# A change to a kernel

A Trainium2 kernel in Tile for eight cores. Each change is traced through the code before it is run; then its result is given, and at the end why.

## The inputs

From the reference program:

~~~python
kernel_name = 'mk_seq_preln_d1_jaxref_r8_29f8b2'
~~~

The reference program's inputs, by name, type and shape, before any split over the cores:

~~~text
L0_attn_x: bfloat16 [32, 256, 128]
L0_attn_in_proj_w: bfloat16 [512, 128]
L0_attn_conv_w: bfloat16 [256, 256, 4]
L0_attn_conv_b: bfloat16 [256]
L0_attn_dt_w: bfloat16 [256, 256]
L0_attn_dt_b: bfloat16 [256]
L0_attn_A_log: bfloat16 [256, 16]
L0_attn_D: bfloat16 [256]
L0_attn_B_w: bfloat16 [16, 256]
L0_attn_C_w: bfloat16 [16, 256]
L0_attn_out_w: bfloat16 [128, 256]
L0_ffn_sg_w: bfloat16 [256, 128]
L0_ffn_su_w: bfloat16 [256, 128]
L0_ffn_sd_w: bfloat16 [128, 256]
L0_ffn_router_w: bfloat16 [8, 128]
L0_ffn_routing_bias: bfloat16 [8]
L0_ffn_wg: bfloat16 [8, 256, 128]
L0_ffn_wu: bfloat16 [8, 256, 128]
L0_ffn_wd: bfloat16 [8, 128, 256]
~~~

## The kernel

This version passes the check below.

~~~python
import contextlib
import concourse.bass as bass
from concourse import mybir
from concourse.masks import make_identity
F32 = mybir.dt.float32
FR = mybir.dt.float32r
BF = mybir.dt.bfloat16
F16 = mybir.dt.float16
ALU = mybir.AluOpType
ACT = mybir.ActivationFunctionType
ENG = mybir.EngineType
PSUM = bass.MemoryType.PSUM
DRAM = bass.MemoryType.DRAM
GB = (1, 1, 1, 1)
B0 = (0, 1, 2, 3)
NG = len(GB)
S = 256
NS = 16
LOOK = 14
def input_shard_spec():
    return {"L0_attn_x": (("core_a", "core_b", "hbm"), None, None)}
def kernel(tc, ins, outs):
    nc = tc.nc
    out = outs[0]
    g_ = lambda n: ins["L0_attn_" + n]
    f_ = lambda n: ins["L0_ffn_" + n]
    x = g_("x")
    st = contextlib.ExitStack()
    with st:
        cp = st.enter_context(tc.tile_pool(name="const", bufs=1))
        wp = st.enter_context(tc.tile_pool(name="work", bufs=3))
        dp = st.enter_context(tc.tile_pool(name="dram", bufs=1, space=DRAM))
        psy = st.enter_context(tc.tile_pool(name="psy", bufs=1, space=PSUM))
        psb = st.enter_context(tc.tile_pool(name="psb", bufs=3, space=PSUM))
        psa = st.enter_context(tc.tile_pool(name="psa", bufs=1, space=PSUM))
        psm = st.enter_context(tc.tile_pool(name="psm", bufs=3, space=PSUM))
        def ps(name="pm", dt=F32, n=512):
            return psm.tile([128, n], dt, name=name, tag="pm")
        xs = [cp.tile([128, GB[g], 2, 128], BF, name=f"xs{g}") for g in range(NG)]
        def load_x(g):
            nc.sync.dma_start(out=xs[g][:].rearrange("k b p d -> k b (p d)"),
                              in_=x[B0[g]:B0[g] + GB[g]].rearrange("b (k p) d -> k b (p d)", p=2))
        cwb = wp.tile([128, 2, 2, 1024], BF, name="cwb", tag="wb", bufs=1)
        cw = cwb[:, 0]
        win = cp.tile([128, 4, 128], BF, name="win")
        dtw = cp.tile([128, 2, 256], BF, name="dtw")
        bcw = cp.tile([16, 2, 256], BF, name="bcw")
        alog = cp.tile([128, 2, NS], BF, name="alog")
        vec = cp.tile([128, 3, 2], BF, name="vec")
        outw = cp.tile([128, 256], BF, name="outw")
        rwn = cp.tile([8, 128], BF, name="rwn")
        rb = cp.tile([128, 8], BF, name="rb")
        wgT = cp.tile([128, 9, 256], BF, name="wgT")
        wuT = cp.tile([128, 9, 256], BF, name="wuT")
        wdT = cp.tile([128, 2, 9 * 128], BF, name="wdT")
        cwsrc = g_("conv_w")[:, :, :].rearrange("(o p) i k -> p o (i k)", p=128)
        nc.scalar.dma_start(out=cwb[:, 0, 0], in_=cwsrc[:, 0])
        nc.sync.dma_start(out=cwb[:, 0, 1], in_=cwsrc[:, 1])
        nc.scalar.dma_start(out=win[:], in_=g_("in_proj_w")[:, :].rearrange("(o p) d -> p o d", p=128))
        load_x(0)
        nc.scalar.dma_start(out=dtw[:], in_=g_("dt_w")[:, :].rearrange("(o p) i -> p o i", p=128))
        nc.sync.dma_start(out=bcw[:, 0], in_=g_("B_w")[:, :])
        nc.sync.dma_start(out=bcw[:, 1], in_=g_("C_w")[:, :])
        with nc.allow_non_contiguous_dma(reason="small"):
            for i, n in enumerate(("conv_b", "dt_b", "D")):
                nc.gpsimd.dma_start(out=vec[:, i, :], in_=g_(n)[:].rearrange("(o p) -> p o", p=128))
        nc.sync.dma_start(out=alog[:], in_=g_("A_log")[:, :].rearrange("(o p) n -> p o n", p=128))
        def ffn_loads():
            for g in range(1, NG):
                load_x(g)
            nc.sync.dma_start(out=outw[:], in_=g_("out_w")[:, :])
            nc.sync.dma_start(out=rwn[:], in_=f_("router_w")[:, :])
            nc.sync.dma_start(out=rb[:], in_=f_("routing_bias")[:].unsqueeze(0).to_broadcast([128, 8]))
            nc.sync.dma_start_transpose(out=wgT[:, 8], in_=f_("sg_w")[:, :])
            nc.sync.dma_start_transpose(out=wuT[:, 8], in_=f_("su_w")[:, :])
            nc.sync.dma_start_transpose(out=wdT[:, :, 1024:1152], in_=f_("sd_w")[:, :])
            for w_, dst in (("wg", wgT), ("wu", wuT)):
                nc.sync.dma_start_transpose(out=dst[:, 0:8].rearrange("p e i -> p (e i)"), in_=f_(w_)[:, :, :].flatten_outer_dims())
            nc.sync.dma_start_transpose(out=wdT[:, :, 0:1024], in_=f_("wd")[:, :, :].flatten_outer_dims())
        def late_loads():
            yield
            yield
            yield from clear_scratch(1)
            yield from clear_scratch(0)
        idf = cp.tile([128, 128], F32, name="idf")
        make_identity(nc, idf[:])
        idb = cp.tile([128, 128], BF, name="idb")
        idh = cp.tile([128, 128], F16, name="idh")
        idr = cp.tile([128, 128], FR, name="idr")
        nc.vector.tensor_copy(idb[:], idf[:])
        nc.vector.tensor_copy(idr[:], idf[:])
        nc.vector.tensor_copy(idh[:], idf[:])
        ones1 = cp.tile([128, 512], BF, name="ones1")
        nc.vector.memset(ones1[:], 1.0)
        eps1 = cp.tile([128, 128], BF, name="eps1")
        nc.vector.memset(eps1[:], 1e-6 / 128)
        nhalf = cp.tile([128, 4], F32, name="nhalf")
        nc.gpsimd.memset(nhalf[:], -0.5)
        xT = [cp.tile([128, GB[g], S + 4], FR, name=f"xT{g}") for g in range(NG)]
        for g in range(NG):
            nc.gpsimd.memset(xT[g][:].bitcast(F32), 0.0)
        vecf = cp.tile([128, 3, 2], F32, name="vecf")
        nc.vector.tensor_copy(vecf[:], vec[:])
        dtb2 = cp.tile([128, 2], F32, name="dtb2")
        nc.vector.tensor_scalar(out=dtb2[:], in0=vecf[:, 1], scalar1=0.5, scalar2=None, op0=ALU.mult)
        A = cp.tile([128, 2, NS], F32, name="A")
        nc.scalar.activation(A[:], alog[:], ACT.Exp)
        nc.vector.tensor_scalar(out=A[:], in0=A[:], scalar1=-0.5, scalar2=None, op0=ALU.mult)
        diagD = cp.tile([128, 2, 128], FR, name="diagD")
        cwT = cwb[:, 1].rearrange("p a (k o) -> p a k o", k=4)
        Wc = cp.tile([128, 4, 256], FR, name="Wc")
        dtwT = cp.tile([128, 2, 256], FR, name="dtwT")
        wzT = cp.tile([128, 256], FR, name="wzT")
        bT = cp.tile([128, 2, 16], FR, name="bT")
        cT = cp.tile([128, 2, 128], FR, name="cT")
        nc.gpsimd.memset(cT[:].bitcast(F32), 0.0)
        def prep_mamba():
            cwv = cw.rearrange("p o (i k) -> p o i k", k=4)
            for it in range(2):
                pt = ps("pt", BF, 1024)
                for o in range(2):
                    for k in range(4):
                        c = (k * 2 + o) * 128
                        nc.tensor.transpose(pt[:, c:c + 128], cwv[:, o, it * 128:(it + 1) * 128, k], idb[:])
                d = cwT[:, it].rearrange("p k o -> p (k o)")
                nc.scalar.copy(out=d[:, 0:512], in_=pt[:, 0:512])
                nc.vector.tensor_copy(d[:, 512:1024], pt[:, 512:1024])
            for kk in range(2):
                pc = ps()
                for k2 in range(2):
                    k = kk * 2 + k2
                    for it in range(2):
                        nc.tensor.matmul(pc[:, k2 * 256:(k2 + 1) * 256], lhsT=win[:, it, :], rhs=cwT[:, it, k, :],
                                         start=(it == 0), stop=(it == 1))
                d = Wc[:, kk * 2:kk * 2 + 2].rearrange("p k o -> p (k o)")
                if kk == 0:
                    nc.scalar.copy(out=d, in_=pc[:])
                else:
                    nc.vector.tensor_copy(d, pc[:])
        def prep_mamba2():
            pt = ps("pt", BF, 1024)
            for it in range(2):
                for o in range(2):
                    c = (it * 2 + o) * 128
                    nc.tensor.transpose(pt[:, c:c + 128], dtw[:, o, it * 128:(it + 1) * 128], idb[:])
            for it in range(2):
                for s in range(2):
                    c = 512 + (it * 2 + s) * 16
                    nc.tensor.transpose(pt[:, c:c + 16], bcw[:, s, it * 128:(it + 1) * 128], idb[0:16, 0:16])
            nc.vector.tensor_copy(dtwT[:].rearrange("p a b -> p (a b)"), pt[:, 0:512])
            bcv = pt[:, 512:576].rearrange("p (a s n) -> p a s n", a=2, s=2)
            nc.scalar.copy(out=bT[:], in_=bcv[:, :, 0, :])
            nc.scalar.copy(out=cT[:, :, 0:16], in_=bcv[:, :, 1, :])
        def prep_z():
            pt = ps("pt", BF, 1024)
            for o in range(2):
                nc.tensor.transpose(pt[:, o * 128:128 + o * 128], win[:, 2 + o, :], idb[:])
            nc.scalar.copy(out=wzT[:], in_=pt[:, 0:256])
            for o in range(2):
                nc.vector.tensor_scalar(out=diagD[:, o, :], in0=idf[:], scalar1=vecf[:, 2, o:o + 1], scalar2=None, op0=ALU.mult)
        outwT = cp.tile([128, 2, 128], FR, name="outwT")
        rwT = cp.tile([128, 8], F32, name="rwT")
        def prep_ffn():
            pt = ps("pt", BF, 1024)
            for it in range(2):
                nc.tensor.transpose(pt[:, it * 128:it * 128 + 128], outw[:, it * 128:it * 128 + 128], idb[:])
            nc.tensor.transpose(pt[:, 256:264], rwn[:], idb[0:8, 0:8])
            yield
            nc.scalar.mul(out=outwT[:].rearrange("p a b -> p (a b)"), in_=pt[:, 0:256], mul=0.5)
            nc.scalar.copy(out=rwT[:], in_=pt[:, 256:264])
            yield
        TT = [GB[g] * S for g in range(NG)]
        u = [cp.tile([128, 2, TT[g]], FR, name=f"u{g}") for g in range(NG)]
        dt = [cp.tile([128, 2, TT[g]], F32, name=f"dt{g}") for g in range(NG)]
        sz = [cp.tile([128, 2, TT[g]], F32, name=f"sz{g}") for g in range(NG)]
        dtuT = [cp.tile([128, 2 * GB[g], 256], FR, name=f"dtuT{g}") for g in range(NG)]
        BT = [cp.tile([128, 8, 2, 2], FR, name=f"BT{g}") for g in range(NG)]
        drow = [dp.tile([16, TT[g]], F16, name=f"drow{g}") for g in range(NG)]
        dw = [dp.tile([8, TT[g]], F16, name=f"dw{g}") for g in range(NG)]
        zt = cp.tile([128, 512], F32, name="zt")
        nc.gpsimd.memset(zt[:], 0.0)
        dsc = [dp.tile([128, 32 * 128], F32, name=f"dsc{i}") for i in range(2)]
        def clear_scratch(i):
            for c in range(4):
                nc.sync.dma_start(out=dsc[i][:, 1024 * c:1024 * c + 1024].rearrange("p (c f) -> p c f", c=2),
                                  in_=zt[:].unsqueeze(1).to_broadcast([128, 2, 512]))
                yield
        def scatter_b(g):
            v = dsc[g % 2][:]
            with nc.allow_non_contiguous_dma(reason="diagonal"):
                nc.sync.dma_start(out=bass.AP(v.tensor, v.offset, [[32 * 128 + 1, 128], [128, 32]]),
                                  in_=BT[g][:].rearrange("p q j n -> p (q j n)").bitcast(F32))
        mine = [cp.tile([128, GB[g], 2, 128], BF, name=f"mine{g}") for g in range(NG)]
        Cb = [None] * NG
        ev_all = []
        CQ = 2
        def ln_stats(g, src, name):
            nt = 2 * GB[g]
            stt = wp.tile([128, nt, 6], F32, name=f"st{name}", tag="st")
            mv = wp.tile([128, nt, 2], F32, name=f"mv{name}", tag="mv")
            for i in range(nt):
                nc.vector.bn_stats(out=stt[:, i, :], in_=src(i))
            for i in range(nt):
                nc.vector.bn_aggr(out=mv[:, i, :], in_=stt[:, i, :])
            rs = wp.tile([128, nt], F32, name=f"rs{name}", tag="rs")
            nc.vector.tensor_scalar(out=rs[:], in0=mv[:, :, 1], scalar1=1e-5, scalar2=None, op0=ALU.add)
            nc.gpsimd.tensor_tensor(out=rs[:], in0=rs[:], in1=nhalf[:, 0:nt], op=ALU.pow)
            return mv, rs
        def ln_apply(g, src, dst, st_, eng):
            mv, rs = st_
            for i in range(2 * GB[g]):
                eng.tensor_scalar(out=dst[:, i, :], in0=src(i), scalar1=mv[:, i, 0:1], scalar2=rs[:, i:i + 1],
                                        op0=ALU.subtract, op1=ALU.mult)
        def front_x(g):
            nb, nt = GB[g], 2 * GB[g]
            src = lambda i: xs[g][:, i // 2, i % 2, :]
            st_ = ln_stats(g, src, f"a{g}")
            yield
            xl = wp.tile([128, nt, 128], FR, name=f"xl{g}", tag="xl", bufs=1)
            ln_apply(g, src, xl, st_, nc.gpsimd if g else nc.vector)
            yield
            pt = ps()
            for i in range(nt):
                nc.tensor.matmul(pt[:, i * 128:(i + 1) * 128], lhsT=xl[:, i, :], rhs=idr[:], start=True, stop=True)
            yield
            ptv = pt[:, 0:nt * 128].rearrange("d (b p k) -> d b k p", b=nb, p=2)
            nc.scalar.copy(out=xT[g][:, :, 4:S + 4].rearrange("d b (k p) -> d b k p", p=2), in_=ptv)
        def load_c(g):
            q = len(Cb[g])
            if q < NS // CQ:
                t = wp.tile([128, CQ, TT[g]], F16, name=f"Cb{g}_{q}", tag="Cb", bufs=8)
                nc.sync.dma_start(out=t[:], in_=drow[g][CQ * q:CQ * q + CQ, :].unsqueeze(0).to_broadcast([128, CQ, TT[g]]))
                Cb[g].append(t)
        def front(g):
            nb, nt, T = GB[g], 2 * GB[g], TT[g]
            pus = []
            for o in range(2):
                pu = ps()
                for k in range(4):
                    nc.tensor.matmul(pu[:, 0:T], lhsT=Wc[:, k, o * 128:(o + 1) * 128],
                                     rhs=xT[g][:, :, 1 + k:1 + k + S], start=(k == 0), stop=(k == 3))
                pus.append(pu)
            yield
            for o in range(2):
                nc.scalar.activation(u[g][:, o, :], pus[o][:, 0:T], ACT.Identity, bias=vecf[:, 0, o:o + 1])
            pds = []
            for o in range(2):
                pd = ps()
                for it in range(2):
                    nc.tensor.matmul(pd[:, 0:T], lhsT=dtwT[:, it, o * 128:(o + 1) * 128], rhs=u[g][:, it, :], start=(it == 0), stop=(it == 1))
                pds.append(pd)
            pb = ps()
            for i in range(nt):
                for it in range(2):
                    nc.tensor.matmul(pb[:, i * 16:(i + 1) * 16], lhsT=u[g][:, it, i * 128:(i + 1) * 128], rhs=bT[:, it, :],
                                     start=(it == 0), stop=(it == 1))
            yield
            dth = wp.tile([128, 2, T], F32, name=f"dth{g}", tag="t4", bufs=2)
            for o in range(2):
                nc.scalar.activation(dth[:, o, :], pds[o][:, 0:T], ACT.Tanh, scale=0.5, bias=dtb2[:, o:o + 1])
            nc.scalar.mul(out=BT[g][:].rearrange("p q j n -> p j q n"), in_=pb[:, 0:nt * 16].rearrange("p (j q n) -> p j q n", j=2, n=2), mul=0.5)
            pc = ps()
            for it in range(2):
                nc.tensor.matmul(pc[:, 0:T], lhsT=cT[:, it, :], rhs=u[g][:, it, :], start=(it == 0), stop=(it == 1))
            yield
            nc.vector.tensor_scalar(out=dt[g][:], in0=dth[:], scalar1=1.0, scalar2=2e-4, op0=ALU.add, op1=ALU.max)
            crow = wp.tile([16, T], F16, name=f"crow{g}", tag="th", bufs=3)
            nc.scalar.copy(out=crow[:], in_=pc[0:16, 0:T])
            Cb[g] = []
            if g:
                scatter_b(g)
            else:
                nc.sync.dma_start(out=drow[g][:], in_=crow[:])
                for q in range(8):
                    load_c(g)
            dtu = wp.tile([128, 2, T], FR, name=f"dtu{g}", tag="t4", bufs=2)
            nc.vector.tensor_tensor(out=dtu[:], in0=dt[g][:], in1=u[g][:].bitcast(F32), op=ALU.mult)
            for o in range(2):
                nc.vector.memset(dt[g][:, o].rearrange("p (b t) -> p b t", t=S)[:, :, 0:1], 1e30)
            pts = []
            for h in range(nb):
                pt = ps()
                for i2 in range(2):
                    for o in range(2):
                        c = (i2 * 2 + o) * 128
                        nc.tensor.matmul(pt[:, c:c + 128], lhsT=dtu[:, o, (2 * h + i2) * 128:(2 * h + i2 + 1) * 128], rhs=idr[:],
                                         start=True, stop=True)
                pts.append(pt)
            yield
            for h in range(nb):
                nc.scalar.copy(out=dtuT[g][:, 2 * h:2 * h + 2, :].rearrange("p a d -> p (a d)"), in_=pts[h][:])
            if g:
                nc.sync.dma_start(out=drow[g][:], in_=crow[:])
                yield
        def zpath(g):
            T = TT[g]
            pzs = []
            for o in range(2):
                pz = ps()
                nc.tensor.matmul(pz[:, 0:T], lhsT=wzT[:, o * 128:(o + 1) * 128], rhs=xT[g][:, :, 4:S + 4], start=True, stop=True)
                pzs.append(pz)
            yield
            th = wp.tile([128, 2, T], F32, name="thz", tag="t4", bufs=2)
            for o in range(2):
                nc.scalar.activation(th[:, o], pzs[o][:, 0:T], ACT.Tanh, scale=0.5)
            yield
            for o in range(2):
                nc.vector.scalar_tensor_tensor(out=sz[g][:, o, :], in0=th[:, o], scalar=1.0, in1=pzs[o][:, 0:T], op0=ALU.add, op1=ALU.mult)
            yield
        def units(g):
            return [(g, q, o, b) for q in range(NS // 2) for o in range(2) for b in range(GB[g])]
        allu = [q for g in range(NG) for q in units(g)]
        atile = {}
        def exp_unit(i):
            g, q, o, b = allu[i]
            nb = GB[g]
            if b == 0 and (nb == 2 or o == 0):
                t = wp.tile([128, 2, 2, S], F32, name="a", tag="a", bufs=LOOK // 2 + 1)
                if nb == 2:
                    for j in range(2):
                        nc.scalar.activation(t[:, :, j, :], dt[g][:, o, :].rearrange("p (b t) -> p b t", b=nb), ACT.Exp,
                                             scale=A[:, o, 2 * q + j:2 * q + j + 1])
                    for b2 in range(2):
                        atile[(g, q, o, b2)] = t[:, b2]
                else:
                    for o2 in range(2):
                        for j in range(2):
                            nc.scalar.activation(t[:, o2, j, :], dt[g][:, o2, :], ACT.Exp, scale=A[:, o2, 2 * q + j:2 * q + j + 1])
                        atile[(g, q, o2, 0)] = t[:, o2]
        diag = {}
        Yt = {}
        def diag_unit(g, q):
            t = wp.tile([128, 2, 2, 128], FR, name="diag", tag="diag", bufs=5)
            if g == 0:
                nc.gpsimd.affine_select(out=t[:], in_=BT[g][:, q].bitcast(F32).unsqueeze(3).to_broadcast([128, 2, 2, 128]),
                                        pattern=[[0, 2], [0, 2], [-1, 128]],
                                        compare_op=ALU.is_equal, fill=0.0, base=0, channel_multiplier=1)
            else:
                nc.sync.dma_start(out=t[:].rearrange("p a b t -> p (a b t)").bitcast(F32), in_=dsc[g % 2][:, 512 * q:512 * q + 512])
            diag[(g, q)] = t
        def start_y(g):
            for b in range(GB[g]):
                t = psy.tile([128, 512], F32, name=f"Y{g}_{b}", tag="Y")
                Yt[(g, b)] = t
                for o in range(2):
                    nc.tensor.matmul(t[:, o * S:(o + 1) * S], lhsT=diagD[:, o, :], rhs=u[g][:, o, b * S:(b + 1) * S], start=(o == 0), stop=False,
                                     skip_group_check=True)
        pbt, hct = {}, {}
        DV = lambda i: (i % 3 == 2 if i < 16 else i % 11 == 10) or i >= len(allu) - 2
        def prod_b(i):
            g, q, o, b = allu[i]
            if (g, q) not in diag:
                diag_unit(g, q)
            dg = diag[(g, q)]
            pb = psb.tile([128, 2, 2, 128], F32, name="pb", tag="pb")
            pbt[i] = pb
            nc.tensor.matmul(pb[:], lhsT=eps1[:], rhs=ones1[:], start=True, stop=False, skip_group_check=True)
            for j in range(2):
                nc.tensor.matmul(pb[:, :, j, :], lhsT=dtuT[g][:, 2 * b + j, o * 128:(o + 1) * 128], rhs=dg[:, 2 * b + j, :, :],
                                 start=False, stop=(j == 1), skip_group_check=True)
        def scan_unit(i):
            g, q, o, b = allu[i]
            while len(Cb[g]) < min(NS // CQ, q + 4):
                load_c(g)
            dv = DV(i)
            h = wp.tile([128, 2, S], F16 if dv else F32, name="h", tag="h")
            nc.vector.tensor_tensor_scan(out=h[:].rearrange("p a t -> p (a t)"), data0=atile[(g, q, o, b)].rearrange("p a t -> p (a t)"),
                                         data1=pbt.pop(i)[:].rearrange("p a j t -> p (a j t)"), initial=0.0, op0=ALU.mult, op1=ALU.add)
            hC = wp.tile([128, 2, S], F16 if dv else FR, name="hC", tag="hC", bufs=4)
            eng = nc.vector if dv else nc.gpsimd
            eng.tensor_tensor(out=hC[:], in0=h[:], in1=Cb[g][q][:, :, b * S:(b + 1) * S], op=ALU.mult)
            hct[i] = hC
        def add_y(i):
            g, q, o, b = allu[i]
            hC = hct.pop(i)
            for j in range(2):
                nc.tensor.matmul(Yt[(g, b)][:, o * S:(o + 1) * S], lhsT=idh[:] if DV(i) else idr[:], rhs=hC[:, j, :],
                                 start=False, stop=(q == NS // 2 - 1 and j == 1), skip_group_check=True)
        def top2(g, pp):
            nt = 2 * GB[g]
            nc.vector.tensor_scalar(out=pp[:], in0=pp[:], scalar1=0.5, scalar2=0.5, op0=ALU.mult, op1=ALU.add)
            m8 = wp.tile([128, nt, 8], F32, name=f"m8{g}", tag="m8")
            for i in range(nt):
                nc.vector.max(out=m8[:, i, :], in_=pp[:, i, :])
            ssum = wp.tile([128, nt], F32, name=f"ssum{g}", tag="ssum")
            nc.vector.tensor_tensor(out=ssum[:], in0=m8[:, :, 0], in1=m8[:, :, 1], op=ALU.add)
            nc.vector.memset(m8[:, :, 2:8], -1.0)
            rep = wp.tile([128, nt, 8], F32, name=f"rep{g}", tag="rep")
            for i in range(nt):
                nc.vector.match_replace(out=rep[:, i, :], in_to_replace=m8[:, i, :], in_values=pp[:, i, :], imm_value=0.0)
            rsum = wp.tile([128, nt], F32, name=f"rsum{g}", tag="rsum")
            nc.vector.reciprocal(rsum[:], ssum[:])
            nc.vector.tensor_tensor(out=pp[:], in0=pp[:], in1=rep[:], op=ALU.subtract)
            wv = wp.tile([128, nt, 8], F16, name=f"wv{g}", tag="wv")
            nc.vector.tensor_tensor(out=wv[:], in0=pp[:], in1=rsum[:].unsqueeze(2).to_broadcast([128, nt, 8]), op=ALU.mult)
            return wv
        def finish(g, acc, x1):
            nc.vector.tensor_tensor(out=mine[g][:].rearrange("k b p d -> k (b p) d"), in0=acc[:], in1=x1[:], op=ALU.add)
            nb, tail = GB[g], g == NG - 1
            if not ev_all:
                ev_all.append(cp.tile([128, 8 * 4 * 256], BF, name="every"))
            every = ev_all[0][:, 2048 * B0[g]:2048 * (B0[g] + nb)].rearrange("k (r b f) -> k r b f", r=8, b=nb)
            mv_ = mine[g][:].rearrange("k b p d -> k (b p d)")
            ev = every.rearrange("k r b f -> k r (b f)")
            with tc.collective(replica_groups=[list(range(8))], shared_outs=[ev], sems=1) as cc:
                (recv,) = cc.sems
                inc = cc.remote_dma_broadcast_einops(ev, mv_, remote_sem=recv, repeat="R p f -> S p R f")
                cc.wait_inc(recv, inc, acquire=[ev])
            ov = out[:, :, :].rearrange("(r b) (k p) d -> k r b (p d)", b=4, p=2)
            for b in range(nb):
                if tail:
                    for hf in range(2):
                        (nc.sync if hf else nc.scalar).dma_start(out=ov[:, 4 * hf:4 * hf + 4, B0[g] + b, :], in_=every[:, 4 * hf:4 * hf + 4, b, :])
                else:
                    nc.sync.dma_start(out=ov[:, :, B0[g] + b, :], in_=every[:, :, b, :])
        def post_tail(g):
            T, nt = S, 2
            yz = wp.tile([128, 2, 2, 128], FR, name=f"yz{g}", tag="t4", bufs=2)
            for o in range(2):
                nc.vector.tensor_tensor(out=yz[:, o].rearrange("q p k -> q k p"),
                                        in0=Yt[(g, 0)][:, o * S:(o + 1) * S].rearrange("q (k p) -> q k p", p=2),
                                        in1=sz[g][:, o, :].rearrange("q (k p) -> q k p", p=2), op=ALU.mult)
            px = ps()
            for i in range(nt):
                for o in range(2):
                    nc.tensor.matmul(px[:, i * 128:(i + 1) * 128], lhsT=yz[:, o, i, :], rhs=outwT[:, o, :], start=(o == 0), stop=(o == 1))
            yield
            x1 = wp.tile([128, nt, 128], F32, name=f"x1_{g}", tag="x1", bufs=2)
            nc.vector.tensor_tensor(out=x1[:].rearrange("k i d -> k (i d)"), in0=px[:, 0:nt * 128],
                                    in1=xs[g][:].rearrange("k b p d -> k (b p d)"), op=ALU.add)
            st_ = ln_stats(g, lambda i: x1[:, i, :], f"b{g}")
            yield
            xt = wp.tile([128, nt, 128], F32, name=f"xt{g}", tag="th", bufs=3)
            ln_apply(g, lambda i: x1[:, i, :], xt, st_, nc.vector if g == NG - 1 else nc.gpsimd)
            if g < NG - 1:
                yield
            pt = ps()
            for i in range(nt):
                nc.tensor.transpose(pt[:, i * 128:(i + 1) * 128], xt[:, i, :], idf[:])
            yield
            xtF = wp.tile([128, T], F32, name=f"xtF{g}", tag="th", bufs=3)
            nc.vector.tensor_copy(xtF[:], pt[:, 0:T])
            xtT = wp.tile([128, T], F16, name=f"xtT{g}", tag="xtT", bufs=2)
            nc.scalar.copy(out=xtT[:], in_=pt[:, 0:T])
            pr = ps()
            for i in range(nt):
                nc.tensor.matmul(pr[:, i * 8:(i + 1) * 8], lhsT=xtF[:, i * 128:(i + 1) * 128], rhs=rwT[:], start=True, stop=True)
            lg = wp.tile([128, nt, 8], F32, name=f"lg{g}", tag="lg")
            nc.vector.tensor_tensor(out=lg[:], in0=pr[:, 0:nt * 8].rearrange("p (a b) -> p a b", b=8), in1=rb[:].unsqueeze(1).to_broadcast([128, nt, 8]), op=ALU.add)
            order = [8] + list(range(8))
            sgb = [wp.tile([128, 4, 512], F16, name=f"sgb{c}", tag="a", bufs=LOOK // 2 + 1) for c in range(3)]
            sgt = [sgb[q // 4][:, q % 4] for q in range(9)]
            def gate(q):
                pg = ps()
                for it in range(2):
                    nc.tensor.matmul(pg[:, it * T:(it + 1) * T], lhsT=wgT[:, order[q], it * 128:(it + 1) * 128], rhs=xtT[:], start=True, stop=True)
                nc.scalar.activation(sgt[q], pg[:], ACT.Silu)
            acc = psa.tile([128, nt, 128], F32, name=f"acc{g}", tag="acc")
            hht = {}
            xws = []
            def up(q, rhs, direct):
                pu = psb.tile([128, 512], F32, name="puy", tag="pb")
                for it in range(2):
                    nc.tensor.matmul(pu[:, it * T:(it + 1) * T], lhsT=wuT[:, order[q], it * 128:(it + 1) * 128], rhs=rhs, start=True, stop=True)
                hh = wp.tile([128, 512], F16, name="hh", tag="hh", bufs=3)
                hht[q] = hh
                if direct:
                    nc.vector.tensor_tensor(out=hh[:], in0=sgt[q], in1=pu[:], op=ALU.mult)
                else:
                    us = wp.tile([128, 512], F16, name="us", tag="us")
                    nc.scalar.copy(out=us[:], in_=pu[:])
                    nc.vector.tensor_tensor(out=hh[:], in0=sgt[q], in1=us[:], op=ALU.mult)
            def upx(q):
                up(q, xws[(q - 1) // 2][:, (q - 1) % 2], q % 2 == 1)
            def down(q):
                hh = hht.pop(q)
                for it in range(2):
                    for i in range(nt):
                        nc.tensor.matmul(acc[:, i, :], lhsT=hh[:, it * T + i * 128:it * T + (i + 1) * 128],
                                         rhs=wdT[:, it, order[q] * 128:(order[q] + 1) * 128],
                                         start=(q == 0 and it == 0 and i == 0), stop=(q == 8 and it == 1), skip_group_check=True)
            def scale2(c):
                pw = (psm if c % 2 else psy).tile([128, 2, T], F32, name="pwb", tag="pm" if c % 2 else "Y")
                for j in range(2):
                    for i in range(nt):
                        nc.tensor.matmul(pw[:, j, i * 128:(i + 1) * 128], lhsT=wv[:, i, 2 * c + j:2 * c + j + 1].to_broadcast([128, 128]),
                                         rhs=idh[:], start=True, stop=True)
                xw = wp.tile([128, 2, T], F16, name=f"xw{g}", tag="xwt", bufs=4)
                xb = xtT[:].unsqueeze(1).to_broadcast([128, 2, T])
                if c < 2:
                    nc.vector.tensor_tensor(out=xw[:], in0=xb, in1=pw[:], op=ALU.mult)
                else:
                    pws = wp.tile([128, 2, T], F16, name="pws", tag="us")
                    nc.scalar.copy(out=pws[:], in_=pw[:])
                    nc.vector.tensor_tensor(out=xw[:], in0=xb, in1=pws[:], op=ALU.mult)
                xws.append(xw)
            gate(0)
            gate(1)
            pp = wp.tile([128, nt, 8], F32, name=f"pp{g}", tag="pp")
            nc.scalar.activation(pp[:], lg[:], ACT.Tanh, scale=0.5)
            up(0, xtT[:], True)
            gate(2)
            gate(3)
            wv = top2(g, pp)
            down(0)
            gate(4)
            scale2(0)
            scale2(1)
            gate(5)
            upx(1)
            upx(2)
            gate(6)
            scale2(2)
            upx(3)
            down(1)
            upx(4)
            down(2)
            gate(7)
            scale2(3)
            upx(5)
            down(3)
            gate(8)
            upx(6)
            down(4)
            upx(7)
            down(5)
            upx(8)
            down(6)
            down(7)
            down(8)
            finish(g, acc, x1)
            yield
        def post(g):
            nb, nt, T = GB[g], 2 * GB[g], TT[g]
            tail = g == NG - 1
            yz = wp.tile([128, 2, nb, 2, 128], FR, name=f"yz{g}", tag="t4", bufs=2)
            for b in range(nb):
                for o in range(2):
                    nc.vector.tensor_tensor(out=yz[:, o, b].rearrange("q p k -> q k p"),
                                            in0=Yt[(g, b)][:, o * S:(o + 1) * S].rearrange("q (k p) -> q k p", p=2),
                                            in1=sz[g][:, o, b * S:(b + 1) * S].rearrange("q (k p) -> q k p", p=2), op=ALU.mult)
            px = ps()
            for i in range(nt):
                for o in range(2):
                    nc.tensor.matmul(px[:, i * 128:(i + 1) * 128], lhsT=yz[:, o, i // 2, i % 2, :], rhs=outwT[:, o, :],
                                     start=(o == 0), stop=(o == 1))
            yield
            x1 = wp.tile([128, nt, 128], F32, name=f"x1_{g}", tag="x1", bufs=2)
            nc.vector.tensor_tensor(out=x1[:].rearrange("k i d -> k (i d)"), in0=px[:, 0:nt * 128],
                                    in1=xs[g][:].rearrange("k b p d -> k (b p d)"), op=ALU.add)
            st_ = ln_stats(g, lambda i: x1[:, i, :], f"b{g}")
            yield
            xt = wp.tile([128, nt, 128], F32, name=f"xt{g}", tag="th", bufs=3)
            ln_apply(g, lambda i: x1[:, i, :], xt, st_, nc.vector if g == NG - 1 else nc.gpsimd)
            if g < NG - 1:
                yield
            pt = ps()
            for i in range(nt):
                nc.tensor.transpose(pt[:, i * 128:(i + 1) * 128], xt[:, i, :], idf[:])
            yield
            xtF = wp.tile([128, T], F32, name=f"xtF{g}", tag="th", bufs=3)
            nc.vector.tensor_copy(xtF[:], pt[:, 0:T])
            xtT = wp.tile([128, T], F16, name=f"xtT{g}", tag="xtT", bufs=2)
            nc.scalar.copy(out=xtT[:], in_=pt[:, 0:T])
            pr = ps()
            for i in range(nt):
                nc.tensor.matmul(pr[:, i * 8:(i + 1) * 8], lhsT=xtF[:, i * 128:(i + 1) * 128], rhs=rwT[:], start=True, stop=True)
            yield
            lg = wp.tile([128, nt, 8], F32, name=f"lg{g}", tag="lg")
            nc.vector.tensor_tensor(out=lg[:], in0=pr[:, 0:nt * 8].rearrange("p (a b) -> p a b", b=8), in1=rb[:].unsqueeze(1).to_broadcast([128, nt, 8]), op=ALU.add)
            yield
            pp = wp.tile([128, nt, 8], F32, name=f"pp{g}", tag="pp")
            nc.scalar.activation(pp[:], lg[:], ACT.Tanh, scale=0.5)
            yield
            wv = top2(g, pp)
            if not tail:
                pw = ps("pw", F16, 1024)
                for i in range(nt):
                    nc.tensor.transpose(pw[0:8, i * 128:(i + 1) * 128], wv[:, i, :], idh[:])
                yield
            xw = {}
            if not tail:
                wrow = wp.tile([8, T], F16, name=f"wrow{g}", tag="wrow", bufs=1)
                nc.scalar.copy(out=wrow[:], in_=pw[0:8, 0:T])
                nc.sync.dma_start(out=dw[g][:], in_=wrow[:])
                wb = wp.tile([128, 8, T], F16, name=f"wb{g}", tag="wb", bufs=1)
                for q in range(2):
                    nc.sync.dma_start(out=wb[:, 4 * q:4 * q + 4, :], in_=dw[g][4 * q:4 * q + 4, :].unsqueeze(0).to_broadcast([128, 4, T]))
            def scale(e):
                t = wp.tile([128, T], F16, name=f"xw{g}", tag="xw", bufs=4)
                if tail:
                    pw = psb.tile([128, 512], F32, name="pwb", tag="pb")
                    for i in range(nt):
                        nc.tensor.matmul(pw[:, i * 128:(i + 1) * 128], lhsT=wv[:, i, e:e + 1].to_broadcast([128, 128]), rhs=idh[:], start=True, stop=True)
                    nc.vector.tensor_tensor(out=t[:], in0=xtT[:], in1=pw[:, 0:T], op=ALU.mult)
                else:
                    nc.gpsimd.tensor_tensor(out=t[:], in0=xtT[:], in1=wb[:, e, :], op=ALU.mult)
                xw[e] = t
            if not tail:
                for _ in range(2):
                    yield
            acc = psa.tile([128, nt, 128], F32, name=f"acc{g}", tag="acc")
            order = [8] + list(range(8))
            fu = [(e, (0, 1)) for e in order] if nb == 1 else [(e, (it,)) for e in order for it in range(2)]
            pgu, hht, sgu = {}, {}, {}
            def up(q):
                e, its = fu[q]
                pg = ps()
                pu = psy.tile([128, 512], F32, name="puy", tag="Y") if tail else ps()
                rhs_u = xtT[:] if e == 8 else xw[e][:]
                for c, it in enumerate(its):
                    nc.tensor.matmul(pg[:, c * T:(c + 1) * T], lhsT=wgT[:, e, it * 128:(it + 1) * 128], rhs=xtT[:], start=True, stop=True)
                for c, it in enumerate(its):
                    nc.tensor.matmul(pu[:, c * T:(c + 1) * T], lhsT=wuT[:, e, it * 128:(it + 1) * 128], rhs=rhs_u, start=True, stop=True)
                pgu[q] = (pg, pu)
            def gate(q):
                pg, pu = pgu.pop(q)
                sg = wp.tile([128, 512], F16, name="sg", tag="sg")
                nc.scalar.activation(sg[:], pg[:], ACT.Silu)
                if tail and q % 2 == 0:
                    sgu[q] = (sg, pu)
                else:
                    us = wp.tile([128, 512], F16, name="us", tag="us")
                    nc.scalar.copy(out=us[:], in_=pu[:])
                    sgu[q] = (sg, us)
            def mul(q):
                hh = wp.tile([128, 512], F16, name="hh", tag="hh", bufs=3)
                a_, b_ = sgu.pop(q)
                nc.vector.tensor_tensor(out=hh[:], in0=a_[:], in1=b_[:], op=ALU.mult)
                hht[q] = hh
            def down(q):
                e, its = fu[q]
                hh = hht.pop(q)
                for c, it in enumerate(its):
                    for i in range(nt):
                        nc.tensor.matmul(acc[:, i, :], lhsT=hh[:, c * T + i * 128:c * T + (i + 1) * 128], rhs=wdT[:, it, e * 128:(e + 1) * 128],
                                         start=(q == 0 and c == 0 and i == 0), stop=(q == len(fu) - 1 and it == 1), skip_group_check=True)
            scale(0)
            yield
            scale(1)
            up(0)
            yield "burst"
            for q in range(len(fu) + 2):
                if q < len(fu):
                    gate(q)
                if 1 <= q <= len(fu):
                    mul(q - 1)
                if q + 3 < len(fu) and fu[q + 3][0] not in xw:
                    scale(fu[q + 3][0])
                if q + 1 < len(fu):
                    up(q + 1)
                if q >= 2:
                    down(q - 2)
                yield "end" if q == len(fu) - 1 else None
            finish(g, acc, x1)
            yield
        def drain(gen):
            for _ in gen:
                pass
        st.enter_context(tc.manual_schedule(engines={ENG.Activation, ENG.SP}))
        if True:
            ffn_loads()
            prep_mamba()
            drain(front_x(0))
            prep_mamba2()
            drain(front(0))
            prep_z()
            ll = late_loads()
            next(ll)
        with tc.manual_schedule(engines={ENG.PE, ENG.DVE, ENG.Pool}):
            lim = [len(units(0))]
            nxt = [0]
            bursting = set()
            def fronts():
                yield from zpath(0)
                for g in range(1, NG):
                    yield from front_x(g)
                    yield from front(g)
                    yield ("front", g)
                    yield from zpath(g)
            def prep():
                for _ in range(4):
                    yield
                yield from prep_ffn()
            streams = [[fronts(), None], [prep(), None]]
            def step_streams():
                for s_ in list(streams):
                    try:
                        r = next(s_[0])
                    except StopIteration:
                        streams.remove(s_)
                        continue
                    if isinstance(r, tuple):
                        lim[0] += len(units(r[1]))
                    elif r == "burst":
                        bursting.add(s_[1])
                    elif r == "end":
                        bursting.discard(s_[1])
            def pump(upto):
                while nxt[0] < min(upto, lim[0]):
                    exp_unit(nxt[0])
                    nxt[0] += 1
            def ensure(k):
                while lim[0] <= k:
                    step_streams()
                pump(k + 1)
            NU = len(allu)
            fresh = None
            i = 0
            pump(4)
            for k in range(3):
                prod_b(k)
            start_y(0)
            for g in range(NG):
                for k in range(len(units(g))):
                    ensure(i)
                    scan_unit(i)
                    if i + 3 < NU:
                        ensure(i + 3)
                        prod_b(i + 3)
                    if i + 4 < NU and lim[0] > i + 4:
                        g2, q2 = allu[i + 4][:2]
                        while len(Cb[g2]) < min(NS // CQ, q2 + 2):
                            load_c(g2)
                    if i + 8 < NU and lim[0] > i + 8 and allu[i + 8][:2] not in diag:
                        diag_unit(*allu[i + 8][:2])
                    if g > 0 and k == 0:
                        add_y(i - 1)
                    elif g > 0 and k == 1:
                        p = post(g - 1)
                        next(p)
                        fresh = [p, g - 1]
                    elif g > 0 and k == 2:
                        start_y(g)
                        add_y(i - 2)
                        add_y(i - 1)
                    elif i >= 1:
                        add_y(i - 1)
                    i += 1
                    next(ll, None)
                    step_streams()
                    if g == NG - 1 and bursting:
                        step_streams()
                    if fresh:
                        streams.insert(0, fresh)
                        fresh = None
                    if not bursting:
                        pump(min(i + min(LOOK, 5 + i // 3), nxt[0] + 2))
            add_y(i - 1)
            streams.insert(0, [post_tail(NG - 1), NG - 1])
            while streams:
                step_streams()
~~~

## The check

Each version is built for the chip and then run in the instruction-level simulator with its race detector on. The run must end, and the outputs must be finite and agree with the reference within bounds. A version can fail by a data race, a semaphore race, a deadlock, NaN or inf, wrong values, a read of memory that it has not written, or a refusal by the build. The simulator fills memory that was never written with NaN and refuses most reads of bytes that still belong to an earlier tile. Tile gives a tile its slot at its first write; tiles of one tag take their slots in the order in which the code first writes them, while other ready work may be reordered; a deadlock over slots is found when the kernel is built.

## Change 1, to the kernel above

~~~diff
--- before.py
+++ after.py
@@ -568,90 +568,101 @@
             yield
             lg = wp.tile([128, nt, 8], F32, name=f"lg{g}", tag="lg")
             nc.vector.tensor_tensor(out=lg[:], in0=pr[:, 0:nt * 8].rearrange("p (a b) -> p a b", b=8), in1=rb[:].unsqueeze(1).to_broadcast([128, nt, 8]), op=ALU.add)
-            yield
+            order = [8] + list(range(8))
+            pgs, pus, uss, sgt, hht, xw = {}, {}, {}, {}, {}, {}
+            wmat = lambda w_, e, it: w_[:, e, it * 128:(it + 1) * 128]
+            def pgate(q):
+                pgs[q] = ps()
+                for it in range(2):
+                    nc.tensor.matmul(pgs[q][:, it * T:(it + 1) * T], lhsT=wmat(wgT, order[q], it), rhs=xtT[:], start=True, stop=True)
+            def silu(q):
+                sgt[q] = wp.tile([128, 512], F16, name="sg", tag="sg", bufs=11)
+                nc.scalar.activation(sgt[q][:], pgs.pop(q)[:], ACT.Silu)
+            def up(q):
+                pus[q] = ps()
+                rhs = xtT[:] if q == 0 else xw.pop(q)[:]
+                for it in range(2):
+                    nc.tensor.matmul(pus[q][:, it * T:(it + 1) * T], lhsT=wmat(wuT, order[q], it), rhs=rhs, start=True, stop=True)
+            def evac(q):
+                uss[q] = wp.tile([128, 512], F16, name="us", tag="us")
+                nc.scalar.copy(out=uss[q][:], in_=pus.pop(q)[:])
+            def mul(q):
+                hht[q] = wp.tile([128, 512], F16, name="hh", tag="hh", bufs=3)
+                nc.vector.tensor_tensor(out=hht[q][:], in0=sgt.pop(q)[:], in1=uss.pop(q)[:], op=ALU.mult)
+            def down(q):
+                hh = hht.pop(q)
+                for it in range(2):
+                    for i in range(nt):
+                        nc.tensor.matmul(acc[:, i, :], lhsT=hh[:, it * T + i * 128:it * T + (i + 1) * 128],
+                                         rhs=wdT[:, it, order[q] * 128:(order[q] + 1) * 128],
+                                         start=(q == 0 and it == 0 and i == 0), stop=(q == 8 and it == 1), skip_group_check=True)
+            def scale(q):
+                xw[q] = wp.tile([128, T], F16, name=f"xw{g}", tag="xw", bufs=4)
+                nc.gpsimd.tensor_tensor(out=xw[q][:], in0=xtT[:], in1=wb[:, q - 1, :], op=ALU.mult)
+            pgate(0)
+            pgate(1)
+            yield "burst"
             pp = wp.tile([128, nt, 8], F32, name=f"pp{g}", tag="pp")
             nc.scalar.activation(pp[:], lg[:], ACT.Tanh, scale=0.5)
-            yield
+            silu(0)
+            silu(1)
+            pgate(2)
+            pgate(3)
+            yield
+            silu(2)
+            silu(3)
             wv = top2(g, pp)
-            if not tail:
-                pw = ps("pw", F16, 1024)
-                for i in range(nt):
-                    nc.tensor.transpose(pw[0:8, i * 128:(i + 1) * 128], wv[:, i, :], idh[:])
+            pw = ps("pw", F16, 1024)
+            for i in range(nt):
+                nc.tensor.transpose(pw[0:8, i * 128:(i + 1) * 128], wv[:, i, :], idh[:])
+            pgate(4)
+            pgate(5)
+            yield
+            silu(4)
+            wrow = wp.tile([8, T], F16, name=f"wrow{g}", tag="wrow", bufs=1)
+            nc.scalar.copy(out=wrow[:], in_=pw[0:8, 0:T])
+            silu(5)
+            nc.sync.dma_start(out=dw[g][:], in_=wrow[:])
+            pgate(6)
+            pgate(7)
+            yield
+            silu(6)
+            silu(7)
+            pgate(8)
+            up(0)
+            yield "end"
+            silu(8)
+            evac(0)
+            wb = wp.tile([128, 8, T], F16, name=f"wb{g}", tag="wb", bufs=1)
+            nc.sync.dma_start(out=wb[:], in_=dw[g][:].unsqueeze(0).to_broadcast([128, 8, T]))
+            yield
+            acc = psa.tile([128, nt, 128], F32, name=f"acc{g}", tag="acc")
+            mul(0)
+            yield
+            down(0)
+            yield
+            scale(1)
+            yield
+            scale(2)
+            up(1)
+            yield
+            for q in range(1, 10):
+                if q < 9:
+                    evac(q)
+                if q >= 2:
+                    mul(q - 1)
+                if q + 2 < 9:
+                    scale(q + 2)
+                if q + 1 < 9:
+                    up(q + 1)
+                if q >= 3:
+                    down(q - 2)
                 yield
-            xw = {}
-            if not tail:
-                wrow = wp.tile([8, T], F16, name=f"wrow{g}", tag="wrow", bufs=1)
-                nc.scalar.copy(out=wrow[:], in_=pw[0:8, 0:T])
-                nc.sync.dma_start(out=dw[g][:], in_=wrow[:])
-                wb = wp.tile([128, 8, T], F16, name=f"wb{g}", tag="wb", bufs=1)
-                for q in range(2):
-                    nc.sync.dma_start(out=wb[:, 4 * q:4 * q + 4, :], in_=dw[g][4 * q:4 * q + 4, :].unsqueeze(0).to_broadcast([128, 4, T]))
-            def scale(e):
-                t = wp.tile([128, T], F16, name=f"xw{g}", tag="xw", bufs=4)
-                if tail:
-                    pw = psb.tile([128, 512], F32, name="pwb", tag="pb")
-                    for i in range(nt):
-                        nc.tensor.matmul(pw[:, i * 128:(i + 1) * 128], lhsT=wv[:, i, e:e + 1].to_broadcast([128, 128]), rhs=idh[:], start=True, stop=True)
-                    nc.vector.tensor_tensor(out=t[:], in0=xtT[:], in1=pw[:, 0:T], op=ALU.mult)
-                else:
-                    nc.gpsimd.tensor_tensor(out=t[:], in0=xtT[:], in1=wb[:, e, :], op=ALU.mult)
-                xw[e] = t
-            if not tail:
-                for _ in range(2):
-                    yield
-            acc = psa.tile([128, nt, 128], F32, name=f"acc{g}", tag="acc")
-            order = [8] + list(range(8))
-            fu = [(e, (0, 1)) for e in order] if nb == 1 else [(e, (it,)) for e in order for it in range(2)]
-            pgu, hht, sgu = {}, {}, {}
-            def up(q):
-                e, its = fu[q]
-                pg = ps()
-                pu = psy.tile([128, 512], F32, name="puy", tag="Y") if tail else ps()
-                rhs_u = xtT[:] if e == 8 else xw[e][:]
-                for c, it in enumerate(its):
-                    nc.tensor.matmul(pg[:, c * T:(c + 1) * T], lhsT=wgT[:, e, it * 128:(it + 1) * 128], rhs=xtT[:], start=True, stop=True)
-                for c, it in enumerate(its):
-                    nc.tensor.matmul(pu[:, c * T:(c + 1) * T], lhsT=wuT[:, e, it * 128:(it + 1) * 128], rhs=rhs_u, start=True, stop=True)
-                pgu[q] = (pg, pu)
-            def gate(q):
-                pg, pu = pgu.pop(q)
-                sg = wp.tile([128, 512], F16, name="sg", tag="sg")
-                nc.scalar.activation(sg[:], pg[:], ACT.Silu)
-                if tail and q % 2 == 0:
-                    sgu[q] = (sg, pu)
-                else:
-                    us = wp.tile([128, 512], F16, name="us", tag="us")
-                    nc.scalar.copy(out=us[:], in_=pu[:])
-                    sgu[q] = (sg, us)
-            def mul(q):
-                hh = wp.tile([128, 512], F16, name="hh", tag="hh", bufs=3)
-                a_, b_ = sgu.pop(q)
-                nc.vector.tensor_tensor(out=hh[:], in0=a_[:], in1=b_[:], op=ALU.mult)
-                hht[q] = hh
-            def down(q):
-                e, its = fu[q]
-                hh = hht.pop(q)
-                for c, it in enumerate(its):
-                    for i in range(nt):
-                        nc.tensor.matmul(acc[:, i, :], lhsT=hh[:, c * T + i * 128:c * T + (i + 1) * 128], rhs=wdT[:, it, e * 128:(e + 1) * 128],
-                                         start=(q == 0 and c == 0 and i == 0), stop=(q == len(fu) - 1 and it == 1), skip_group_check=True)
-            scale(0)
-            yield
-            scale(1)
-            up(0)
-            yield "burst"
-            for q in range(len(fu) + 2):
-                if q < len(fu):
-                    gate(q)
-                if 1 <= q <= len(fu):
-                    mul(q - 1)
-                if q + 3 < len(fu) and fu[q + 3][0] not in xw:
-                    scale(fu[q + 3][0])
-                if q + 1 < len(fu):
-                    up(q + 1)
-                if q >= 2:
-                    down(q - 2)
-                yield "end" if q == len(fu) - 1 else None
+            down(8 - 0 - 1 + 0) if 7 in hht else None
+            mul(8) if 8 in uss else None
+            yield
+            down(8)
+            yield
             finish(g, acc, x1)
             yield
         def drain(gen):
@@ -739,7 +750,7 @@
                     i += 1
                     next(ll, None)
                     step_streams()
-                    if g == NG - 1 and bursting:
+                    if g == NG - 1 and k >= 9 and not bursting:
                         step_streams()
                     if fresh:
                         streams.insert(0, fresh)
~~~

### Trace

1. Hunks in order.
 - `post`, body after `lg`: new helpers `pgate`, `silu`, `up`, `evac`, `mul`, `down`, `scale`. They touch PSUM tag "pm" (3 banks), SBUF tags "sg" (now `bufs=11`), "us", "hh", "xw", "wb", and `acc` (pool `psa`, `bufs=1`).
 - `post`, new order: all nine gates run before the up/down loop, "burst" and "end" move, and the number of yields changes.
 - `post`, end: two conditional expressions, then `down(8)`, then `finish`.
 - Main loop: the extra `step_streams()` of the last group now needs `k >= 9 and not bursting`.

2. Space. Does "sg" still fit? A slot is 512 F16 = 1024 B, so 11 slots instead of 3 add 8192 B. The const pool sums to 91,264 B (`every` 16,384; `u`, `dt`, `sz`, `dtuT` 8,192 each; the FFN weights 13,824; the rest smaller). The work pool sums to 110,496 B ("a" 32,768, "sg" 11,264, "diag" 10,240, "wb", "Cb" and "hC" 8,192 each, "h" 6,144, others). The total is 201,760 B, against about 212,992 B usable by the Trainium skill's SBUF page. It fits. PSUM pools are unchanged: 1 + 3 + 1 + 3 = 8 banks.

3. Operands. `pgate` and `up` write two 256-column halves of one F32 bank with F16 moving and BF stationary data, as the removed `up` did. `scale` is on Pool with `xtT` and `wb`, both SBUF, so the rule that GpSimd cannot reach PSUM is kept. `pw` is [128, 1024] F16, 2048 B, one bank. The broadcast `dw[g][:].unsqueeze(0).to_broadcast([128, 8, T])` fills all of `wb`, and `scale(q)` reads `wb[:, q - 1]` for q = 1..8 after #11 has emitted that load. The indexing agrees with `order`.

4. The gate phase in "pm". `pw`, `pgs[4]`, `pgs[5]` are written in that order, while ACT runs `silu(4)`, then the copy from `pw`, then `silu(5)`. Can a front stream holding banks block `silu(4)` for ever? The worst holder is `zpath`, with two banks kept for two steps. If `pzs` is written one step before `pw`, its tanh is emitted in the step of `pw`, after the post but before `silu(4)`. Its `scalar_tensor_tensor` on DVE depends only on that tanh, and the scans ahead of it use `prod_b` issued three units earlier. The two banks come free and `pgs[4]` gets one. `pds` plus `pb` take three banks, but their ACT readers also precede `silu(4)`. No cycle appears here.

5. Count the yields of the new `post`; #n names the `next()` that reaches yield n. #1 px, #2 stats, #3 xt, #4 transposes, #5 pr, #6 "burst", #7 `pgate(2)`/`pgate(3)`, #8 `pw`, #9 `wrow`, #10 "end", #11 `wb`, #12 `mul(0)`, #13 `down(0)`, #14 `scale(1)`, #15 `scale(2)`/`up(1)`. The loop q = 1..9 gives #16..#24.
 - First trip q = 1: `evac(1)`, `scale(3)`, `up(2)`.
 - Middle q = 5: `evac(5)`, `mul(4)`, `scale(7)`, `up(6)`, `down(3)`.
 - Last q = 9: `mul(8)`, `down(7)`.
 
 After it, `7 in hht` and `8 in uss` are both false, since both were popped; #25 does nothing. #26 emits `down(8)` and #27 emits `finish`. All nine downs are present once, so the values would be complete.

6. Do overlapping posts share `acc` safely? Post(1) starts 16 steps behind post(0), since each group has 16 units and neither start sees an extra step in between. Its first `acc` write, #13, falls when post(0) would be at #29, past its `finish` at #27. Post(2) against post(1) has the same offset, and later double steps advance both. The one `wb` slot also clears: `scale(8)` is #21 and the next `wb` load comes with the predecessor at #27.

7. Now post(2) against `post_tail(3)`. In group 3, post(2) makes #1 at k = 1 and is inserted after that iteration's step. k = 2..8 give #2..#8. At k = 9, #9 runs with `bursting` still set from #6, so no extra step follows. At k = 10, #10 yields "end", the set empties and the extra step gives #11. k = 11: #12, #13. k = 12: #14, #15. k = 13: #16, #17. k = 14: #18, #19. k = 15: #20, #21. `ensure` adds no steps, because `fronts` reaches ("front", 3) at its 36th step, before unit 48.

8. The tail is then put in front: `streams.insert(0, [post_tail(NG - 1), NG - 1])`. Its yields are px (1), stats (2), transposes (3); with g = NG - 1 its code has no yield after `ln_apply`. Its fourth `next` runs everything from `xtF` to `finish`, with no yield inside. Rounds: tail 1 then post(2) #22; tail 2 then #23; tail 3 then #24; tail 4, before #25.

9. So the tail's `down(0)` is issued to PE ahead of post(2)'s `down(8)` of #26. Does `acc` have a second bank? `psa` has `bufs=1`, both tiles use `tag="acc"`, and both `psa.tile` calls name the same slot. The tail's first `acc` matmul needs post(2)'s `acc` released, which needs `down(8)` on PE and the DVE add in `finish`, both later in the code. PE is in `tc.manual_schedule(engines={ENG.PE, ENG.DVE, ENG.Pool})`, so its code order stands. PE waits for a release that only a later PE instruction can bring about.

10. Is that count at odds with the old code? There, post(1)'s burst was still open in group 3, giving double steps at k = 0, 1, 2. Post(2) then reached #13 at k = 11 and #21 at k = 15, and tail rounds 1 to 3 carried it to #24, where its 24-yield body emits `finish`. The tail's fourth step came just after. The new body has 27 yields and arrives three steps late.

11. Weighing. Space, operands, `wb` and the "pm" banks close. The `acc` cycle follows from fixed Python counts, independent of timing, and should be met while the build allocates slots. The remaining doubt is whether the manual schedule could let `down(8)` overtake, which its printed use does not suggest. The forecast is a slot deadlock at the tail's first `acc` matmul.

Verdict before the run: it deadlocks (chance of passing: 5 in 100).

### Result

The version deadlocked.

~~~text
concourse.bass_interp.DeadlockException: Deadlock detected!
Tile acc3_2226 (needed by I-2265, InstMatmult from kernel.py::479) is waiting for a slot of tag 'acc' of pool 'psa' (bufs=1); all of that tag's slots are held by acc2_2052.
If the tiles on a line above must be live at the same time, raise bufs= for their tag or give some of them another tag.
Core 0, ins I-2266, InstMatmult from kernel.py::479 deadlocked waiting for instruction I-2265, InstMatmult from kernel.py::479 to start in instruction I-2266
Core 0, ins I-2267, InstMatmult from kernel.py::479 deadlocked waiting for instruction I-2265, InstMatmult from kernel.py::479 to start in instruction I-2267
Core 0, ins I-2270, InstMatmult from kernel.py::456 deadlocked waiting for instruction I-2268, InstMatmult from kernel.py::479 to start in instruction I-2270
Core 0, ins I-2271, InstMatmult from kernel.py::456 deadlocked waiting for instruction I-2270, InstMatmult from kernel.py::456 to start in instruction I-2271
Core 0, ins I-2272, InstActivation from kernel.py::457 deadlocked waiting for instruction I-2270, InstMatmult from kernel.py::456 to complete in instruction I-2272
Core 0, ins I-2272, InstActivation from kernel.py::457 deadlocked waiting for instruction I-2271, InstMatmult from kernel.py::456 to complete in instruction I-2272
Core 0, ins I-2274, InstMatmult from kernel.py::486 deadlocked waiting for instruction I-2271, InstMatmult from /opt
~~~

## Trying a fix

Step 9 found this fault: `acc3_2226` waits for the single slot that `acc2_2052` holds, at I-2265 on line 479. A repair must emit post(2)'s `down(8)` and `finish` before the tail's fourth step; draining it after three shared rounds keeps the change's order and overlap.

~~~diff
--- before.py
+++ after.py
@@ -760,4 +760,7 @@
             add_y(i - 1)
             streams.insert(0, [post_tail(NG - 1), NG - 1])
+            for _ in range(3):
+                step_streams()
+            drain(streams.pop()[0])
             while streams:
                 step_streams()
~~~

Three rounds bring the tail to its transposes and post(2) to #24. By then `fronts`, `prep` and post(1) have ended, so the popped stream is post(2). The drain emits `down(8)` and `finish`, which take no "pm" bank, while the tail holds only `pt`. Then `acc2` can be released before `acc3` is written. No tile is added. The remaining risk is a value fault or race that the deadlock hid, which the trace makes unlikely. Chance of passing: 89 in 100.

The patched version passed the check.

The run confirms that closing post(2) before the tail's fourth step removes the deadlock for the check; it was not run on a chip. The patch cures the fault and keeps the whole change. It gives up only the chance to issue the part of the tail's fourth step before its `down(0)`, the first gates among it, ahead of `down(8)`.

"must emit … before the tail's fourth step" is too strict: before the tail's `down(0)` is enough, so three `yield`s inside `post_tail` just before it, one for each of post(2)'s #25 to #27, could also serve.

## Why change 1 failed

The rule: where a tag has one slot and the release of its holder needs an instruction that stands later in the fixed order of the engine that waits for the slot, the wait cannot end. Here the last use is the DVE add in `finish`, and that add needs `down(8)`, which stands later on PE. It rests on `bufs=1`, on `ENG.PE` in `manual_schedule`, and on the message. Before the change, the 24-yield body of `post` emitted `finish` in the third shared round, one step before the tail first wrote `acc`.

On a chip. The build stops while the instructions are being ordered, so no program exists and nothing reaches a chip.

The trace in hindsight. The forecast was right. Step 9 decided it, on the counts of steps 5, 7 and 8, which hold. Step 10's account of the old body also holds: 24 yields, with double steps at k = 0, 1, 2 and from k = 11.

Step 2's 201,760 B recounts with each tile padded to 32 B. The message settles step 11's doubt: `down(8)` did not overtake. The patched version keeps the gate phase, the `wb` reuse and `bufs=11`, so the closures in steps 2, 4 and 6 stand there. The run showed no second fault.

To carry over. When a change lengthens a generator that is interleaved by counted `next` calls, recount at which step it emits the last use of every single-slot tag, and compare that with the step at which the next stream first writes that tag on an engine whose order is fixed by hand.
